# A change to a kernel

A Trainium2 kernel in raw Bass. Each change is traced through the code before it is run; then its result is given, and at the end why.

## The inputs

The reference program's inputs, by name, type and shape:

~~~text
L0_attn_resid: float32 [4, 512, 512]
L0_attn_Wq: float32 [512, 512]
L0_attn_Wk: float32 [512, 128]
L0_attn_Wv: float32 [512, 128]
L0_attn_Wo: float32 [512, 512]
L0_ffn_W_gate: float32 [1376, 512]
L0_ffn_W_up: float32 [1376, 512]
L0_ffn_W_down: float32 [512, 1376]
~~~

## The kernel

This version passes the check below. Parts that the changes do not touch are left out, as marked.

~~~python
from contextlib import ExitStack
import concourse.bass as bass
from concourse import mybir
F32 = mybir.dt.float32
F32R = mybir.dt.float32r
BF16 = mybir.dt.bfloat16
AXIS = mybir.AxisListType
ALU = mybir.AluOpType
ACT = mybir.ActivationFunctionType
P = 128
B, T, D = 4, 512, 512
NKV, GROUP, DH = 8, 4, 16
F = 1376
TT, KC = T // P, D // P
QT = D // P
KVW = NKV * DH
FT = -(-F // P)
FW = [min(P, F - P * f) for f in range(FT)]
SCALE = float(DH) ** -0.5
EPS = 1e-5
MASKED = -1.0e30
CHUNK_N = [T - P * c for c in range(TT)]
CHUNK_AT = [sum(CHUNK_N[:c]) for c in range(TT + 1)]
HEADS_OF = [2 if 2 * n <= T else 1 for n in CHUNK_N]
BANK_AT = [sum(GROUP // h for h in HEADS_OF[:i]) for i in range(TT + 1)]
BANKS_OF = BANK_AT[TT]
S_BANKS = 3
ROWS = 3 * DH
PAIR = 2 * ROWS
# ... lines 30 to 38 stand in the diff
    number, n = {}, 0
    for s in range(TT * NKV):
        if s % TT == 0:
            number[s] = n
            n += 1
        elif s in slots:
# ... lines 45 to 47 left out
UNIT_NO, UNITS = unit_numbers(UNIT_SLOT)
PRE_DENSE = KC + N_ROPE + 1
PRE_UNITS = PRE_DENSE + 1
# ... lines 51 to 57 stand in the diff
        def psum(name, shape):
            return ctx.enter_context(nc.psum_tensor(name, shape, F32))
        def sem(name):
            return ctx.enter_context(nc.semaphore(name))
        ident = sb("ident", [P, P])
        ident_b = sb("ident_b", [P, P], BF16)
        mask_q = sb("mask_q", [P, 2, P], BF16)
        mask_k = sb("mask_k", [P, 2, P], BF16)
        half = sb("half", [P, TT])
# ... lines 67 to 73 stand in the diff
        stats = sb("stats", [P, TT, 6])
        mean_var = sb("mean_var", [P, TT, 2])
        var_eps = sb("var_eps", [P, TT])
        rstd = sb("rstd", [P, TT])
        xn = sb("xn", [P, TT, D])
# ... lines 79 to 84 left out
        v_next = sb("v_next", [P, TT, KVW])
        v_ones = sb("v_ones", [P, TT, NKV, 2 * DH])
        q_rows = [sb(f"q_rows{r}", [PAIR_M, GROUP, T]) for r in range(RING)]
        k_rows = [sb(f"k_rows{r}", [PAIR_M, T]) for r in range(RING)]
        m_raw = sb("m_raw", [P, 2, TT * GROUP])
        m_parts = sb("m_parts", [P, 2, TT, 2, GROUP])
# ... lines 91 to 96 stand in the diff
        ps_d = psum("ps_d", [P, T])
        def dense_bank(unit):
            if isinstance(unit, int) and unit < PRE_DENSE and unit % PRE_BANKS:
# ... lines 100 to 108 left out
        raw_copied = sem("raw_copied")
# ... lines 110 to 128 left out
        m_split = sem("m_split")
        m_staged = [sem(f"m_staged{r}") for r in range(2)]
        scores_t_ready = sem("scores_t_ready")
# ... lines 132 to 137 stand in the diff
        block = ctx.enter_context(nc.Block())
        @block.sync
        def _(sp):
            sp.dma_start(x_in[:], d["x"][0].rearrange("(t p) n -> p t n", p=P)).then_inc(x_loaded, DMA)
            for at, name, width in ((0, "wq", D), (D, "wk", KVW), (D + KVW, "wv", KVW)):
                sp.dma_start(w_raw[:, :, at:at + width],
# ... lines 144 to 146 left out
            for name in ("wo", "wg", "wu", "wd"):
                sp.dma_start(d[name + "_raw"], d[name]).then_inc(raw_copied, DMA)
            def store_rotated(b, k):
                sp.wait_ge(r_lo_ready, N_ROPE * b + k + 1)
                to = d["k_parts"][b] if k == 0 else d["q_parts"][b, P // DH * (k - 1):P // DH * k]
                for part, tile in enumerate((r_hi, r_lo, r_hi) if k == 0 else (r_hi, r_hi, r_lo)):
                    sp.dma_start(to[:, part], tile[:, k % 2, :].bitcast(F32)).then_inc(r_stored[k], DMA)
            def stage_rows(b, g, n):
                used = BANKS_OF * (n - RING + 1)
                if not isinstance(used, int):
# ... lines 157 to 161 left out
                if positive(used):
                    sp.wait_ge(scores_t_ready, used)
                r = g % RING
                heads = d["q_parts"][b, GROUP * g:GROUP * (g + 1)].rearrange("(i s) p w t -> s (p w) i t", s=2)
                for s in range(2):
                    sp.dma_start(q_rows[r][ROWS * s:ROWS * (s + 1), s:GROUP:2, :], heads[s]
# ... lines 168 to 171 left out
            def stage_max(g, unit):
                sp.wait_ge(dense_evacuated, unit + 1)
                sp.dma_start(q_rows[g % RING][PAIR:PAIR_M], m_t[g % 2][:]).then_inc(m_staged[g % 2], DMA)
# ... lines 175 to 180 stand in the diff
                    sp.dma_start(x_in[:], d["x"][b + 1].rearrange("(t p) n -> p t n", p=P)).then_inc(x_loaded, DMA)
                for slot in range(TT * NKV):
                    g, i = slot // TT, slot % TT
                    unit0 = UNITS * b + PRE_UNITS
                    if i == 1 and (has_next or g < NKV - 1):
                        stage_max(g + 1, unit0 + (UNIT_NO[slot - 1] if has_next else g))
                    if i == 1 and g >= 1:
# ... lines 188 to 197 stand in the diff
                store_rotated(0, k)
                if k in (1, 2):
# ... lines 200 to 203 left out
            with sp.Fori(1, B - 1) as b:
                iteration(b, True)
# ... lines 206 to 212 stand in the diff
        def _(pool):
            pool.memset(half[:], -0.5)
# ... lines 215 to 236 left out
            def rotate(b, k, unit):
                r = k % 2
                pool.wait_ge(dense_evacuated, unit + 1)
                nc.gpsimd.tensor_tensor(rot_s[:, r], rot_s[:, r], sin[:], ALU.mult).then_inc(rope_sin, 1)
# ... lines 241 to 252 left out
        def _(act):
            def xt_high(unit, kc):
                act.wait_ge(dense_ready, unit + 1)
                nc.scalar.copy(xt_hi[:, kc], dense_bank(unit)).then_inc(xt_hi_ready, 1)
            def rotated_high(b, k):
# ... lines 258 to 262 left out
                nc.scalar.copy(r_hi[:, k % 2], rot_c[:, k % 2]).then_inc(r_hi_ready, 1)
            def v_evacuate(unit):
                act.wait_ge(dense_ready, unit + 1)
                act.wait_ge(dense_evacuated, unit)
                nc.scalar.copy(v_next[:].rearrange("p t n -> p (t n)"), dense_bank(unit)).then_inc(dense_evacuated, 1)
            def v_place(b, unit):
                act.wait_ge(dense_evacuated, unit + 1)
                nc.scalar.copy(v_ones[:, :, :, 0:DH].rearrange("p t h w -> p (t h) w"),
                               v_next[:].rearrange("p t (h w) -> p (t h) w", w=DH)).then_inc(v_ready, 1)
            def max_evacuate(b, g, unit):
                act.wait_ge(dense_ready, unit + 1)
                if not isinstance(b, int) or b >= 1 or g >= 2:
                    act.wait_ge(m_staged[g % 2], DMA * (NKV // 2 * b + g // 2))
                nc.scalar.copy(m_t[g % 2][:], ps_d[0:2 * GROUP, :]).then_inc(dense_evacuated, 1)
            def exponentials(b, g, c):
                heads = HEADS_OF[c]
                for u in range(GROUP // heads):
                    n = BANKS_OF * (NKV * b + g) + BANK_AT[c] + u
                    if c == 0 and u == 0:
                        if positive(NKV * b + max(g - 1, 0)):
                            act.wait_ge(pv_done, NKV * b + max(g - 1, 0))
                    act.wait_ge(scores_t_ready, n + 1)
                    nc.scalar.activation(
                        probs[:, g % 2, heads * u:heads * (u + 1), CHUNK_AT[c]:CHUNK_AT[c + 1]],
                        ps_t[:, (BANK_AT[c] + u) % S_BANKS, 0:heads * CHUNK_N[c]].rearrange("p (j t) -> p j t", j=heads),
                        ACT.Exp, scale=SCALE).then_inc(exp_done, 1)
            def o_evacuate(b, g):
                act.wait_ge(pv_done, NKV * b + g + 1)
                if positive(NKV // 2 * b + g // 2):
                    act.wait_ge(o_stored[g % 2], DMA * (NKV // 2 * b + g // 2))
                nc.scalar.copy(o_sb[:, g % 2], ps_o[:]).then_inc(o_evacuated, 1)
            def iteration(b, has_next):
# ... lines 295 to 302 stand in the diff
                    if has_next and kind == "V":
# ... lines 304 to 313 stand in the diff
            act.wait_ge(w_loaded, 3 * DMA)
            for c in range(KC):
                nc.scalar.copy(w_hi[:, c], w_raw[:, c]).then_inc(w_hi_ready, 1)
# ... lines 317 to 323 left out
            max_evacuate(0, 0, PRE_UNITS - 1)
            iteration(0, True)
            with act.Fori(1, B - 1) as b:
                iteration(b, True)
            iteration(B - 1, False)
        @block.vector
        def _(dve):
            swap = [(p + DH // 2) % DH + DH * (p // DH) for p in range(32)]
# ... lines 332 to 337 left out
            def layernorm_apply(b, t):
                dve.wait_ge(rstd_ready, b + 1)
                nc.vector.tensor_scalar(xn[:, t], x_in[:, t], mean_var[:, t, 0:1], rstd[:, t:t + 1],
                                        ALU.subtract, ALU.mult).then_inc(xn_ready, 1)
            def xt_low(b, kc, unit):
                dve.wait_ge(xt_hi_ready, KC * b + kc + 1)
                nc.vector.tensor_tensor(xt_lo[:, kc], dense_bank(unit), xt_hi[:, kc].bitcast(F32),
                                        ALU.subtract).then_inc(dense_evacuated, 1)
# ... lines 346 to 355 left out
            def rotated_low(b, k):
                r = k % 2
                dve.wait_ge(r_hi_ready, N_ROPE * b + k + 1)
                nc.vector.tensor_tensor(r_lo[:, r], rot_c[:, r], r_hi[:, r].bitcast(F32),
                                        ALU.subtract).then_inc(r_lo_ready, 1)
            def row_max(n, g, i, between=()):
                heads, width = HEADS_OF[i], CHUNK_N[i]
                for u in range(GROUP // heads):
                    at = GROUP * (TT - 1 - i) + heads * u
                    dve.wait_ge(scores_ready, BANKS_OF * n + BANK_AT[i] + u + 1)
                    nc.vector.tensor_reduce(
                        out=m_raw[:, g % 2, at:at + heads], op=ALU.max, axis=AXIS.X,
                        in_=ps_s[:, (BANK_AT[i] + u) % S_BANKS, 0:heads * width].rearrange("p (j t) -> p j t", j=heads)
# ... lines 369 to 371 left out
            def split_max(n, g):
                r = g % 2
                raw = m_raw[:, r, :].rearrange("p (q j) -> p q j", j=GROUP)
                hi = m_parts[:, r, :, 0, :]
                lo = m_parts[:, r, :, 1, :]
                dve.wait_ge(max_done, BANKS_OF * (n + 1))
# ... lines 378 to 383 stand in the diff
                if kind == "T":
                    work.append(lambda: xt_low(b + 1, k, unit0 + UNIT_NO[slot - 1]))
                elif kind == "R":
                    work += [lambda: rope_cos(b + 1, k, unit0 + UNIT_NO[slot - 1]), lambda: rope_swap(k, unit0 + UNIT_NO[slot - 1])]
                kind, split = UNIT_SLOT.get(slot - LO_AFTER, "--")
                if kind == "R":
                    work.append(lambda: rotated_low(b + 1, split))
                if slot == MEAN_SLOT:
                    work.append(layernorm_mean)
                for at, step in ((STATS_SLOT, layernorm_stats), (APPLY_SLOT, layernorm_apply)):
                    if 0 <= slot - at < TT // 2:
                        for t in range(2 * (slot - at), 2 * (slot - at) + 2):
                            work.append(lambda step=step, t=t: step(b + 1, t))
                return work
            def iteration(b, has_next):
                unit0 = UNITS * b + PRE_UNITS
                for slot in range(TT * NKV):
                    g, i = slot // TT, slot % TT
# ... lines 402 to 412 stand in the diff
            for t in range(TT):
                layernorm_stats(0, t)
# ... lines 415 to 418 left out
            for c in range(KC):
                dve.wait_ge(w_hi_ready, c + 1)
                nc.vector.tensor_tensor(w_lo[:, c], w_raw[:, c], w_hi[:, c].bitcast(F32),
                                        ALU.subtract).then_inc(w_split, 1)
# ... lines 423 to 442 left out
        def _(pe):
# ... lines 444 to 449 left out
            def transposed_x(b, kc, unit, t):
                if t == 0:
                    pe.wait_ge(xn_ready, TT * (b + 1))
                bank_free(unit, t)
                mm = nc.tensor.transpose(dense_bank(unit)[:, P * t:P * (t + 1)], xn[:, t, P * kc:P * (kc + 1)], ident[:])
                if t == TT - 1:
                    mm.then_inc(dense_ready, 1)
            def project(k, unit, c):
                at = D if k == 0 else P * (k - 1)
# ... lines 459 to 482 left out
            def scores(b, g, i, j):
                n = NKV * b + g
                r, q = g % RING, TT - 1 - i
                heads, width = HEADS_OF[i], CHUNK_N[i]
                u, place = j // heads, j % heads
                if i == 0 and j == 0:
                    pe.wait_ge(rows_staged[r], ROW_DMAS * (NKV // RING * b + g // RING + 1))
# ... lines 490 to 499 left out
            def transposed_max(n, g, unit):
                pe.wait_ge(m_split, n + 1)
                bank_free(unit, 0)
                for q in range(TT):
                    mm = nc.tensor.transpose(ps_d[0:2 * GROUP, P * q:P * (q + 1)],
                                             m_parts[:, g % 2, q].rearrange("p w j -> p (w j)"), ident[:])
                mm.then_inc(dense_ready, 1)
            def scores_t(b, g, c, j):
                n = NKV * b + g
                r = g % RING
                heads, width = HEADS_OF[c], CHUNK_N[c]
                u, place = j // heads, j % heads
                if c == 0 and j == 0:
                    pe.wait_ge(m_staged[g % 2], DMA * (NKV // 2 * b + g // 2 + 1))
# ... lines 514 to 516 left out
                bank = ps_t[:, (BANK_AT[c] + u) % S_BANKS, 0:heads * width].rearrange("p (j t) -> p j t", j=heads)
# ... lines 518 to 522 left out
            def weighted_v(b, g, c):
                n = NKV * b + g
                pe.wait_ge(exp_done, BANKS_OF * n + BANK_AT[c + 1])
                if c == 0:
                    if positive(n):
# ... lines 528 to 530 left out
                for j in range(GROUP):
                    mm = nc.tensor.matmul(ps_o[32 * j:32 * j + 2 * DH, P * c:T], v_ones[:, c, g, :],
                                          probs[:, g % 2, j, CHUNK_AT[c]:CHUNK_AT[c + 1]],
# ... lines 534 to 536 left out
            def iteration(b, has_next):
                unit0 = UNITS * b + PRE_UNITS
                for slot in range(TT * NKV):
                    g, i = slot // TT, slot % TT
                    kind, k = UNIT_SLOT.get(slot, "--") if has_next else "--"
                    for j in range(GROUP):
                        if has_next or g < NKV - 2:
                            scores(b, g + 2, i, j)
                        scores_t(b, g, i, j)
                        if j == 2 and i >= 1:
# ... lines 547 to 556 stand in the diff
                kind = "T" if unit < KC else "R" if unit < KC + N_ROPE else "V"
                if unit == KC:
                    pe.wait_ge(w_split, KC)
                for piece in range(4):
                    dense(0, kind, unit - KC if kind == "R" else unit, unit, piece)
            for g in range(2):
                for i in range(TT):
                    for j in range(GROUP):
# ... lines 565 to 567 left out
            with pe.Fori(1, B - 1) as b:
                iteration(b, True)
            iteration(B - 1, False)
WO_SLOT = 3
def ring_units(has_next):
    units = []
    for f in range(FT):
        units += [("gate", f), ("up", f)]
        if has_next and 0 <= f - WO_SLOT < TT:
            units.append(("wo", f - WO_SLOT))
    if has_next:
        units += [("T", kc) for kc in range(KC)]
    return {u: n for n, u in enumerate(units)}
BANKS = 4
RING_PRE = {u: n for n, u in enumerate([("wo", t) for t in range(TT)] + [("T", c) for c in range(KC)])}
# ... lines 583 to 608 stand in the diff
        rstd = sb("rstd2", [P, 1])
        xt = [sb(f"x2t_{p}", [P, KC, T], F32R) for p in ("hi", "lo")]
        h = sb("h", [P, 2, T])
        h_parts = [sb(f"h_{p}", [P, 2, T], F32R) for p in ("hi", "lo")]
        bank = [ctx.enter_context(nc.psum_tensor(f"bank{k}", [P, T], F32)) for k in range(BANKS)]
# ... lines 614 to 633 stand in the diff
        ln_stats = sem("ln2_stats")
        ln_mean = sem("ln2_mean")
# ... lines 636 to 647 left out
        down_done = sem("down_done")
        y_loaded = sem("y_loaded")
# ... lines 650 to 668 stand in the diff
                    sp.dma_start(w[1][:, :, P * f:P * f + m].bitcast(F32),
# ... lines 670 to 723 stand in the diff
            with sp.Fori(1, B - 1) as b:
                iteration(b, True)
            iteration(B - 1, False)
            sp.wait_ge(y_stored, TT * DMA * B)
            sp.wait_ge(x1_stored, TT * DMA * B)
        @block.gpsimd
        def _(pool):
# ... lines 731 to 737 left out
            with pool.Fori(0, B * TT) as n:
# ... lines 739 to 743 left out
        def _(act):
            def split_ffn_hi(f):
                act.wait_ge(ffn_loaded[f], W_DMAS)
                m = FW[f]
                for w in (wg, wu):
# ... lines 749 to 759 stand in the diff
            def iteration(b, has_next):
                units = RING_FULL if has_next else RING_LAST
                first = isinstance(b, int) and b == 0
                for f in range(FT):
# ... lines 764 to 767 left out
                    nc.scalar.activation(h[0:m, r], bank[units["gate", f] % BANKS][0:m, :], ACT.Silu
# ... lines 769 to 771 left out
                        act.wait_ge(down_done, FT * b if f < 2 else n - 1)
                    nc.scalar.copy(h_parts[0][0:m, r], h[0:m, r]).then_inc(h_hi_ready, 1)
# ... lines 774 to 792 stand in the diff
            with act.Fori(1, B - 1) as b:
                iteration(b, True)
            iteration(B - 1, False)
        @block.vector
        def _(dve):
            def split_ffn_lo(f):
                m = FW[f]
                for k, w in enumerate((wg, wu)):
                    at = P * f
                    dve.wait_ge(ffn_hi_ready, 3 * f + k + 1)
                    nc.vector.tensor_tensor(w[1][:, :, at:at + m], w[1][:, :, at:at + m].bitcast(F32),
                                            w[0][:, :, at:at + m].bitcast(F32), ALU.subtract).then_inc(ffn_split, 1)
# ... lines 805 to 823 stand in the diff
                dve.wait_ge(x1_ready, n + 1)
                nc.vector.bn_stats(stats[:], xn[:, t]).then_inc(ln_stats, 1)
            def mean():
                nc.vector.bn_aggr(mean_var[:], stats[:]).then_inc(ln_mean, 1)
            def normalise(n, t):
                dve.wait_ge(rstd_ready, n + 1)
                dve.wait_ge(x1_stored, DMA * (n + 1))
                nc.vector.tensor_scalar(xn[:, t], xn[:, t], mean_var[:, 0:1], rstd[:, 0:1], ALU.subtract,
                                        ALU.mult).then_inc(xn_ready, 1)
            def xt_lo(b, kc, units):
                k = units["T", kc] % BANKS
                dve.wait_ge(xt_hi_ready, KC * b + kc + 1)
                nc.vector.tensor_tensor(xt[1][:, kc], bank[k][:], xt[0][:, kc].bitcast(F32),
                                        ALU.subtract).then_inc(xt_ready, 1)
            def iteration(b, has_next):
                units = RING_FULL if has_next else RING_LAST
                first = isinstance(b, int) and b == 0
                for f in range(FT):
                    n, m, r = FT * b + f, FW[f], f % 2
                    stats_of = f - WO_SLOT - 2
                    normalised = has_next and 0 <= stats_of < TT
# ... lines 845 to 848 left out
                    nc.vector.tensor_tensor(h[0:m, r], h[0:m, r], bank[units["up", f] % BANKS][0:m, :],
                                            ALU.mult).then_inc(h_ready, 1)
# ... lines 851 to 853 left out
                    nc.vector.tensor_tensor(h_parts[1][0:m, r], h[0:m, r], h_parts[0][0:m, r].bitcast(F32),
                                            ALU.subtract).then_inc(h_lo_ready, 1)
                    if first and f + 2 < FT:
                        split_ffn_lo(f + 2)
                    if normalised:
                        normalise(TT * (b + 1) + stats_of, stats_of)
                    if has_next:
                        t = f - WO_SLOT + 1
# ... lines 862 to 869 stand in the diff
                dve.wait_ge(y_loaded, DMA * (b + 1))
# ... lines 871 to 890 stand in the diff
            for kc in range(KC):
                xt_lo(0, kc, RING_PRE)
            iteration(0, True)
            with dve.Fori(1, B - 1) as b:
                iteration(b, True)
            iteration(B - 1, False)
        @block.tensor
        def _(pe):
            PRODUCTS = ((0, 0), (0, 1), (1, 0))
            def three_products(out, weights, moving, chunks):
                for c in range(chunks):
                    for n, (w, m) in enumerate(PRODUCTS):
                        mm = nc.tensor.matmul(out, weights(w, c), moving(m, c), start=(c == 0 and n == 0),
                                              stop=(c == chunks - 1 and n == 2))
                return mm
            def wait_bank(unit, units, b):
                order = list(units)
                if unit >= BANKS:
                    name, t = order[unit - BANKS]
                    wait_read(name, t, b, units)
                elif units is not RING_PRE:
                    k = unit % BANKS
                    if isinstance(b, int) and b == 0:
                        name, t = list(RING_PRE)[len(RING_PRE) - BANKS + k]
                    else:
                        name, t = [u for u, q in RING_FULL.items() if q % BANKS == k][-1]
                    wait_read(name, t, b - 1, None)
            def wait_read(name, t, b, units):
# ... lines 919 to 921 left out
                elif name == "up":
                    pe.wait_ge(h_ready, FT * b + t + 1)
                elif name == "wo":
                    pe.wait_ge(x1_ready, TT * (b + ahead) + t + 1)
                else:
# ... lines 927 to 935 stand in the diff
                pe.wait_ge(xn_ready, TT * (b + 1))
                wait_bank(unit, units, at)
                for t in range(TT):
                    mm = nc.tensor.transpose(bank[unit % BANKS][:, P * t:P * (t + 1)],
                                             xn[:, t, P * kc:P * (kc + 1)], ident[:])
                mm.then_inc(xt_done, 1)
            def down(b, f):
                n, m, r = FT * b + f, FW[f], f % 2
                pe.wait_ge(h_lo_ready, n + 1)
                if f == 0 and (not isinstance(b, int) or b > 0):
                    pe.wait_ge(y_evacuated, TT * b)
                for t in range(TT):
                    for k, (w, p) in enumerate(PRODUCTS):
                        mm = nc.tensor.matmul(ps_y[:, t], h_parts[w][0:m, r, P * t:P * (t + 1)], wd[p][0:m, f, :],
                                              start=(f == 0 and k == 0), stop=(f == FT - 1 and k == 2))
                mm.then_inc(down_done, 1)
            def iteration(b, has_next):
                units = RING_FULL if has_next else RING_LAST
                first = isinstance(b, int) and b == 0
                pe.wait_ge(xt_ready, KC * (b + 1))
                for f in range(FT):
# ... lines 957 to 959 left out
                    for name, w, ready in (("gate", wg, gate_ready), ("up", wu, up_ready)):
                        unit = units[name, f]
                        wait_bank(unit, units, b)
                        three_products(bank[unit % BANKS][0:m, :], lambda q, c: w[q][:, c, P * f:P * f + m],
                                       lambda q, c: xt[q][:, c, :], KC).then_inc(ready, 1)
                    if has_next and 0 <= f - WO_SLOT < TT:
                        project_out(b + 1, f - WO_SLOT, units, b)
                    if f >= 1:
                        down(b, f - 1)
                if has_next:
                    for kc in range(KC):
# ... lines 971 to 977 stand in the diff
                transposed_x(0, kc, RING_PRE, 0)
            iteration(0, True)
            with pe.Fori(1, B - 1) as b:
# ... lines 981 to 988 stand in the diff
    theta, factor, lo, hi, length = 500000.0, 32.0, 1.0, 4.0, 1024
    at = np.arange(0, DH, 2, dtype=f) / f(DH)
    freq = f(1.0 / (2.0 * np.pi)) * np.power(f(theta), -at)
    low, high = f(lo / length), f(hi / length)
    scaled = np.where(freq < low, freq / f(factor), freq)
    smooth = np.clip((f(length) * freq - f(lo)) / f(hi - lo), f(0), f(1))
# ... lines 995 to 998 left out
    heads = P // DH
    return (np.tile(np.concatenate([cos, cos]), (heads, 1)).astype(f),
            np.tile(np.concatenate([-sin, sin]), (heads, 1)).astype(f))
# ... lines 1002 to 1016 left out
    for name, shape in (("q_parts", (B, D // DH, 3, DH, T)), ("k_parts", (B, NKV, 3, DH, T)),
                        ("o", (B, NKV, P, T)), ("inverse", (B, NKV * GROUP, T)), ("x1", (B, T, D)), ("wo_raw", (D, D)), ("wg_raw", (D, F)),
                        ("wu_raw", (D, F)), ("wd_raw", (F, D))):
# ... lines 1020 to 1024 left out
~~~

## The check

Each version is built for the chip and then run in the instruction-level simulator with its race detector on. The run must end, and the outputs must be finite and agree with the reference within bounds. A version can fail by a data race, a semaphore race, a deadlock, NaN or inf, wrong values, a read of memory that it has not written, or a refusal by the build. The simulator fills memory that was never written with NaN and refuses most reads of bytes that still belong to an earlier tile.

## Change 1, to the kernel above

~~~diff
--- before.py
+++ after.py
@@ -30,9 +30,14 @@
 PAIR_M = PAIR + 2
 RING = 4
 DMA = 16
+MAX_LATE = False
+MAX_AFTER, T_AFTER = 2, 1
 STATS_SLOT, MEAN_SLOT, APPLY_SLOT = 2, 4, 5
-UNIT_SLOT = {7: ("T", 0), 9: ("T", 1), 11: ("T", 2), 13: ("T", 3), 15: ("R", 0), 17: ("R", 1),
-             19: ("R", 2), 21: ("V", 0), 23: ("R", 3), 26: ("R", 4)}
+UNIT_SLOT = {7: ("T", 0), 9: ("T", 1), 10: ("T", 2), 11: ("T", 3), 13: ("R", 0), 15: ("R", 1),
+             18: ("R", 2), 21: ("V", 0), 23: ("R", 3), 26: ("R", 4)}
+SUMS_SLOT, INVERSE_SLOT = 2, 8
+WO_LOAD, RESIDUAL_LOAD, O_LOAD, WO_HI, WO_LO = 10, 14, (18, 20, 25), 14, 18
+SCALE_SLOTS, CTX_HI, CTX_LO = (22, 26), 23, 24
 HI_AFTER, LO_AFTER = 3, 4
 N_ROPE = 1 + QT
 def unit_numbers(slots):
@@ -51,7 +56,50 @@
 PRE_BANKS = 1 + S_BANKS
 def positive(count):
     return not isinstance(count, int) or count > 0
-def phase_1(nc, d):
+class Handover:
+    def __init__(self, nc, ctx):
+        def sb(name, shape, dt=F32):
+            return ctx.enter_context(nc.sbuf_tensor(name, shape, dt))
+        def sem(name):
+            return ctx.enter_context(nc.semaphore(name))
+        self.wo = [sb(f"wo_{p}", [P, KC, D], F32R) for p in ("hi", "lo")]
+        self.o_in = sb("o_in", [P, 2, QT, P])
+        self.inverse = sb("inverse", [P, 2, QT, P])
+        self.x_res = sb("x_res", [P, 2, D])
+        self.ctx = [sb(f"ctx_{p}", [P, QT, P], F32R) for p in ("hi", "lo")]
+        self.ctx_scaled = sem("ctx_scaled")
+        self.ctx_hi_ready = sem("ctx_hi_ready")
+        self.ctx_lo_ready = sem("ctx_lo_ready")
+        self.wo_loaded = sem("wo_loaded")
+        self.wo_hi_ready = sem("wo_hi_ready")
+        self.wo_split = sem("wo_split")
+        self.o_loaded = [sem(f"o_loaded{r}") for r in range(2)]
+        self.xres_loaded = [sem(f"xres_loaded{r}") for r in range(2)]
+def load_o(sp, d, to, b, t):
+    o = d["o"][b].rearrange("g (j s w) t -> s (g j) w t", j=GROUP, s=2)[0]
+    for c in range(KC):
+        heads, at = slice(P // DH * c, P // DH * (c + 1)), slice(P * t, P * (t + 1))
+        sp.dma_start(to.o_in[:, t % 2, c], o[heads, :, at]).then_inc(to.o_loaded[t % 2], DMA)
+        sp.dma_start(to.inverse[:, t % 2, c], d["inverse"][b, heads, at].unsqueeze(1).broadcast_to(
+            [P // DH, DH, P])).then_inc(to.o_loaded[t % 2], DMA)
+def load_residual(sp, d, to, b, t):
+    sp.dma_start(to.x_res[:, t % 2], d["x"][b, P * t:P * (t + 1)]).then_inc(to.xres_loaded[t % 2], DMA)
+def scale_ctx(dve, to, b, t):
+    r = t % 2
+    dve.wait_ge(to.o_loaded[r], 2 * KC * DMA * (TT // 2 * b + t // 2 + 1))
+    dve.tensor_tensor(to.o_in[:, r], to.o_in[:, r], to.inverse[:, r], ALU.mult).then_inc(to.ctx_scaled, 1)
+def ctx_high(act, to, b, t, parts):
+    act.wait_ge(to.ctx_scaled, TT * b + t + 1)
+    act.copy(parts[0][:], to.o_in[:, t % 2]).then_inc(to.ctx_hi_ready, 1)
+def ctx_low(dve, to, b, t, parts):
+    dve.wait_ge(to.ctx_hi_ready, TT * b + t + 1)
+    dve.tensor_tensor(parts[1][:], to.o_in[:, t % 2], parts[0][:].bitcast(F32), ALU.subtract
+                      ).then_inc(to.ctx_lo_ready, 1)
+def row_sums(d, b):
+    return d["o"][b].rearrange("g (j s w) (k t) -> s w (g j) k t", j=GROUP, s=2, k=TT)[1, 0]
+def row_inverses(d, b):
+    return d["inverse"][b].rearrange("h (k t) -> (h k) t", k=TT)
+def phase_1(nc, d, to):
     with ExitStack() as ctx:
         def sb(name, shape, dt=F32):
             return ctx.enter_context(nc.sbuf_tensor(name, shape, dt))
@@ -67,7 +115,6 @@
         eps = sb("eps", [P, TT])
         cos = sb("cos", [P, T])
         sin = sb("sin", [P, T])
-        w_raw = sb("w_raw", [P, KC, D + 2 * KVW])
         w_hi = sb("w_hi", [P, KC, D + 2 * KVW], F32R)
         w_lo = sb("w_lo", [P, KC, D + 2 * KVW], F32R)
         x_in = sb("x_in", [P, TT, D])
@@ -91,6 +138,8 @@
         m_t = [sb(f"m_t{r}", [2 * GROUP, T]) for r in range(2)]
         probs = sb("probs", [P, 2, GROUP, CHUNK_AT[TT]])
         o_sb = sb("o_sb", [P, 2, T])
+        sums = sb("sums", [P, P])
+        w_raw = probs[:].rearrange("p r j t -> p (r j t)")[:, 0:KC * (D + 2 * KVW)].rearrange("p (c n) -> p c n", c=KC)
         ps_s = psum("ps_s", [P, S_BANKS, T])
         ps_t = psum("ps_t", [P, S_BANKS, T])
         ps_o = psum("ps_o", [P, T])
@@ -132,6 +181,9 @@
         exp_done = sem("exp_done")
         pv_done = sem("pv_done")
         o_evacuated = sem("o_evacuated")
+        sums_loaded = sem("sums_loaded")
+        inverse_ready = sem("inverse_ready")
+        inverse_stored = sem("inverse_stored")
         o_stored = [sem(f"o_stored{r}") for r in range(2)]
         R_STORE = 3 * DMA
         ROW_DMAS = 4 * DMA
@@ -175,6 +227,28 @@
             def store_o(b, g):
                 sp.wait_ge(o_evacuated, NKV * b + g + 1)
                 sp.dma_start(d["o"][b, g], o_sb[:, g % 2, :]).then_inc(o_stored[g % 2], DMA)
+            def load_sums(b):
+                for stored in o_stored:
+                    sp.wait_ge(stored, DMA * NKV // 2 * (b + 1))
+                sp.dma_start(sums[:], row_sums(d, b)).then_inc(sums_loaded, DMA)
+            def store_inverse(b):
+                sp.wait_ge(inverse_ready, b + 1)
+                sp.dma_start(row_inverses(d, b), sums[:]).then_inc(inverse_stored, DMA)
+            def prepare_phase_2(slot):
+                if slot == WO_LOAD:
+                    sp.wait_ge(raw_copied, 4 * DMA)
+                    sp.dma_start(to.wo[1][:].bitcast(F32), d["wo_raw"].rearrange("(c p) n -> p c n", p=P)
+                                 ).then_inc(to.wo_loaded, DMA)
+                if slot == RESIDUAL_LOAD:
+                    load_residual(sp, d, to, 0, 0)
+                    load_residual(sp, d, to, 0, 1)
+                if slot in O_LOAD:
+                    t = O_LOAD.index(slot)
+                    if t == 0:
+                        sp.wait_ge(inverse_stored, (B - 1) * DMA)
+                    if t == 2:
+                        sp.wait_ge(to.ctx_lo_ready, 1)
+                    load_o(sp, d, to, 0, t)
             def iteration(b, has_next):
                 if has_next:
                     sp.wait_ge(xn_ready, TT * (b + 1))
@@ -188,10 +262,16 @@
                         store_o(b, g - 1)
                     if has_next and UNIT_SLOT.get(slot - LO_AFTER, "-")[0] == "R":
                         store_rotated(b + 1, UNIT_SLOT[slot - LO_AFTER][1])
-                    if i == 2 and g + 3 < NKV:
+                    if i == 1 and g + 3 < NKV:
                         stage_rows(b, g + 3, NKV * b + g + 3)
-                    if i == 2 and g + 3 >= NKV and has_next:
+                    if i == 1 and g + 3 >= NKV and has_next:
                         stage_rows(b + 1, g + 3 - NKV, NKV * b + g + 3)
+                    if positive(b) and slot == SUMS_SLOT:
+                        load_sums(b - 1)
+                    if positive(b) and slot == INVERSE_SLOT + 1:
+                        store_inverse(b - 1)
+                    if not has_next:
+                        prepare_phase_2(slot)
                 store_o(b, NKV - 1)
             sp.wait_ge(rows_cleared, 2 * RING)
             for k in range(N_ROPE):
@@ -206,7 +286,6 @@
             iteration(B - 1, False)
             for stored in o_stored:
                 sp.wait_ge(stored, DMA * NKV // 2 * B)
-            sp.wait_ge(raw_copied, 4 * DMA)
             for stored in r_stored:
                 sp.wait_ge(stored, R_STORE * B)
         @block.gpsimd
@@ -295,8 +374,6 @@
                 unit0 = UNITS * b + PRE_UNITS
                 for slot in range(TT * NKV):
                     g, i = slot // TT, slot % TT
-                    if i == 1 and (has_next or g < NKV - 1):
-                        max_evacuate(b, g + 1, unit0 + (UNIT_NO[slot - 1] if has_next else g))
                     kind, k = UNIT_SLOT.get(slot - 1, "--")
                     if has_next and kind == "T":
                         xt_high(unit0 + UNIT_NO[slot - 1], k)
@@ -304,10 +381,20 @@
                         v_evacuate(unit0 + UNIT_NO[slot - 1])
                     if i == 1 and g >= 1:
                         o_evacuate(b, g - 1)
+                    if MAX_LATE and i == 1 and (has_next or g < NKV - 1):
+                        max_evacuate(b, g + 1, unit0 + (UNIT_NO[slot - 1] if has_next else g))
                     exponentials(b, g, i)
+                    if not MAX_LATE and i == 0 and (has_next or g < NKV - 1):
+                        max_evacuate(b, g + 1, unit0 + (UNIT_NO[slot] if has_next else g))
                     kind, k = UNIT_SLOT.get(slot - HI_AFTER, "--")
                     if has_next and kind == "R":
                         rotated_high(b + 1, k)
+                    if not has_next and slot == CTX_HI:
+                        ctx_high(act, to, 0, 0, to.ctx)
+                    if not has_next and WO_HI <= slot < WO_HI + KC:
+                        c = slot - WO_HI
+                        act.wait_ge(to.wo_loaded, DMA)
+                        nc.scalar.copy(to.wo[0][:, c], to.wo[1][:, c].bitcast(F32)).then_inc(to.wo_hi_ready, 1)
                 o_evacuate(b, NKV - 1)
                 if has_next:
                     v_place(b, unit0 + UNIT_NO[[s for s, u in UNIT_SLOT.items() if u[0] == "V"][0]])
@@ -378,6 +465,15 @@
                 nc.vector.tensor_copy(hi.bitcast(F32R), raw).then_inc(m_hi_ready, 1)
                 dve.wait_ge(m_hi_ready, n + 1)
                 nc.vector.tensor_tensor(lo.bitcast(F32R), raw, hi, ALU.subtract).then_inc(m_split, 1)
+            def invert_sums(b):
+                dve.wait_ge(sums_loaded, DMA * (b + 1))
+                if positive(b):
+                    dve.wait_ge(inverse_stored, DMA * b)
+                nc.vector.reciprocal(sums[:], sums[:]).then_inc(inverse_ready, 1)
+            def split_wo(c):
+                dve.wait_ge(to.wo_hi_ready, c + 1)
+                nc.vector.tensor_tensor(to.wo[1][:, c], to.wo[1][:, c].bitcast(F32), to.wo[0][:, c].bitcast(F32),
+                                        ALU.subtract).then_inc(to.wo_split, 1)
             def other_work(b, slot, unit0):
                 work = []
                 kind, k = UNIT_SLOT.get(slot - 1, "--")
@@ -402,11 +498,20 @@
                     if has_next and slot == MEAN_SLOT:
                         dve.wait_ge(ln_stats, TT * (b + 2))
                     others = other_work(b, slot, unit0) if has_next else []
+                    if positive(b) and slot == INVERSE_SLOT:
+                        others.append(lambda: invert_sums(b - 1))
+                    if not has_next and WO_LO <= slot < WO_LO + KC:
+                        others.append(lambda: split_wo(slot - WO_LO))
+                    if not has_next and slot == CTX_LO:
+                        others.append(lambda: ctx_low(dve, to, 0, 0, to.ctx))
+                    if not has_next and slot in SCALE_SLOTS:
+                        others.append(lambda: scale_ctx(dve, to, 0, SCALE_SLOTS.index(slot)))
                     if has_next or g < NKV - 2:
                         row_max(NKV * b + g + 2, g, i, others)
+                        others = others[GROUP // HEADS_OF[i]:]
                         if i == TT - 1:
                             split_max(NKV * b + g + 2, g)
-                    for work in others[GROUP // HEADS_OF[i]:]:
+                    for work in others:
                         work()
             for r in range(RING):
                 nc.vector.memset(k_rows[r][PAIR:PAIR_M], -1.0).then_inc(rows_cleared, 1)
@@ -547,10 +652,13 @@
                             weighted_v(b, g, i - 1)
                         elif j == 2 and g >= 1:
                             weighted_v(b, g - 1, TT - 1)
-                        if kind != "-":
+                        if i == 0 and j == MAX_AFTER and (has_next or g < NKV - 1):
+                            transposed_max(NKV * b + g + 1, g + 1, unit0 + (UNIT_NO[slot] if has_next else g))
+                        if kind == "T" and j == T_AFTER:
+                            for t in range(TT):
+                                transposed_x(b + 1, k, unit0 + UNIT_NO[slot], t)
+                        elif kind in ("R", "V"):
                             dense(b + 1, kind, k, unit0 + UNIT_NO[slot], j)
-                    if i == 0 and (has_next or g < NKV - 1):
-                        transposed_max(NKV * b + g + 1, g + 1, unit0 + (UNIT_NO[slot] if has_next else g))
                 weighted_v(b, NKV - 1, TT - 1)
             pe.wait_ge(consts_ready, 1)
             for unit in range(KC + N_ROPE + 1):
@@ -583,26 +691,22 @@
 RING_FULL = ring_units(True)
 RING_LAST = ring_units(False)
 assert len(RING_PRE) % BANKS == 0
-def phase_2(nc, d):
+def phase_2(nc, d, to):
     with ExitStack() as ctx:
         def sb(name, shape, dt=F32):
             return ctx.enter_context(nc.sbuf_tensor(name, shape, dt))
         def sem(name):
             return ctx.enter_context(nc.semaphore(name))
-        wo = [sb(f"wo_{p}", [P, KC, D], F32R) for p in ("hi", "lo")]
         wg = [sb(f"wg_{p}", [P, KC, F], F32R) for p in ("hi", "lo")]
         wu = [sb(f"wu_{p}", [P, KC, F], F32R) for p in ("hi", "lo")]
         wd = [sb(f"wd_{p}", [P, FT, D], F32R) for p in ("hi", "lo")]
         ident = sb("ident2", [P, P])
         half = sb("half2", [P, 1])
         eps = sb("eps2", [P, 1])
-        o_in = sb("o_in", [P, 2, QT, P])
-        inverse = sb("inverse", [P, 2, QT, P])
-        ctx_t = [sb(f"ctx_{p}", [P, QT, P], F32R) for p in ("hi", "lo")]
-        x_res = sb("x_res", [P, 2, D])
+        wo, o_in, inverse, x_res = to.wo, to.o_in, to.inverse, to.x_res
         xn = sb("xn2", [P, TT, D])
         y = sb("y", [P, TT, D])
-        sums = y[:, 0:B, 0:P]
+        sums = y[:, 0, 0:P]
         stats = sb("stats2", [P, 6])
         mean_var = sb("mean_var2", [P, 2])
         var_eps = sb("var_eps2", [P, 1])
@@ -614,20 +718,12 @@
         ps_y = ctx.enter_context(nc.psum_tensor("ps_y", [P, TT, D], F32))
         ident_step = sem("ident_step")
         ident_ready = sem("ident_ready")
-        wo_loaded = sem("wo_loaded")
-        wo_hi_ready = sem("wo_hi_ready")
-        wo_split = sem("wo_split")
         ffn_loaded = [sem(f"ffn_loaded{f}") for f in range(FT)]
         ffn_hi_ready = sem("ffn_hi_ready")
         ffn_split = sem("ffn_split")
-        o_loaded = [sem(f"o_loaded{r}") for r in range(2)]
-        sums_loaded = sem("sums_loaded")
-        inverse_stored = sem("inverse_stored")
-        xres_loaded = [sem(f"xres_loaded{r}") for r in range(2)]
+        sums_loaded = sem("sums2_loaded")
+        inverse_stored = sem("inverse2_stored")
         recip_done = sem("recip_done")
-        ctx_scaled = sem("ctx_scaled")
-        ctx_hi_ready = sem("ctx_hi_ready")
-        ctx_lo_ready = sem("ctx_lo_ready")
         wo_done = sem("wo_done")
         x1_ready = sem("x1_ready")
         x1_stored = sem("x1_stored")
@@ -650,19 +746,19 @@
         y_evacuated = sem("y_evacuated")
         y_stored = sem("y_stored")
         W_DMAS = 3 * DMA
+        def ctx_parts(b, t):
+            if isinstance(b, int) and b == 0 and t in (1, 2):
+                return [p[:, t - 1].rearrange("p (c t) -> p c t", c=QT) for p in h_parts]
+            return [p[:] for p in to.ctx]
         block = ctx.enter_context(nc.Block())
         @block.sync
         def _(sp):
-            def load_o(b, t):
-                n = TT * b + t
-                if positive(n - 1):
-                    sp.wait_ge(ctx_lo_ready, n - 1)
-                o = d["o"][b].rearrange("g (j s w) t -> s (g j) w t", j=GROUP, s=2)[0]
-                for c in range(KC):
-                    heads, at = slice(P // DH * c, P // DH * (c + 1)), slice(P * t, P * (t + 1))
-                    sp.dma_start(o_in[:, t % 2, c], o[heads, :, at]).then_inc(o_loaded[t % 2], DMA)
-                    sp.dma_start(inverse[:, t % 2, c], d["inverse"][b, heads, at].unsqueeze(1).broadcast_to(
-                        [P // DH, DH, P])).then_inc(o_loaded[t % 2], DMA)
+            def load_next_o(b, t):
+                sp.wait_ge(to.ctx_lo_ready, TT * b + t - 1)
+                load_o(sp, d, to, b, t)
+            def load_next_residual(b, t):
+                sp.wait_ge(x1_ready, TT * b + t - 1)
+                load_residual(sp, d, to, b, t)
             def load_ffn(f):
                 m = FW[f]
                 for w, name in ((wg, "wg_raw"), (wu, "wu_raw")):
@@ -670,54 +766,39 @@
                                  d[name].rearrange("(c p) n -> p c n", p=P)[:, :, P * f:P * f + m]
                                  ).then_inc(ffn_loaded[f], DMA)
                 sp.dma_start(wd[1][0:m, f].bitcast(F32), d["wd_raw"][P * f:P * f + m]).then_inc(ffn_loaded[f], DMA)
-            def load_residual(b, t):
-                n = TT * b + t
-                if not isinstance(n, int) or n >= 2:
-                    sp.wait_ge(x1_ready, n - 1)
-                sp.dma_start(x_res[:, t % 2], d["x"][b, P * t:P * (t + 1)]).then_inc(xres_loaded[t % 2], DMA)
             def store_x1(b, t):
                 sp.wait_ge(x1_ready, TT * b + t + 1)
                 sp.dma_start(d["x1"][b, P * t:P * (t + 1)], xn[:, t]).then_inc(x1_stored, DMA)
             def iteration(b, has_next):
-                if not isinstance(b, int) or b > 0:
+                if positive(b):
                     sp.wait_ge(y_stored, TT * DMA * b)
+                else:
+                    sp.wait_ge(inverse_stored, DMA)
                 sp.wait_ge(x1_stored, TT * DMA * (b + 1))
                 sp.dma_start(y[:], d["x1"][b].rearrange("(t p) n -> p t n", p=P)).then_inc(y_loaded, DMA)
                 if has_next:
                     for t in range(2):
-                        load_o(b + 1, t)
-                        load_residual(b + 1, t)
+                        load_next_o(b + 1, t)
+                        load_next_residual(b + 1, t)
                     for t in range(TT):
                         if t + 2 < TT:
-                            load_o(b + 1, t + 2)
+                            load_next_o(b + 1, t + 2)
                         store_x1(b + 1, t)
                         if t + 2 < TT:
-                            load_residual(b + 1, t + 2)
+                            load_next_residual(b + 1, t + 2)
                 for t in range(TT):
                     sp.wait_ge(y_evacuated, TT * b + t + 1)
                     sp.dma_start(d["out"][b, P * t:P * (t + 1)], y[:, t]).then_inc(y_stored, DMA)
-            for b in range(B):
-                o = d["o"][b].rearrange("g (j s w) (k t) -> s w (g j) k t", j=GROUP, s=2, k=TT)
-                sp.dma_start(sums[:, b], o[1, 0]).then_inc(sums_loaded, DMA)
-            load_residual(0, 0)
-            load_residual(0, 1)
-            sp.dma_start(wo[1][:].bitcast(F32), d["wo_raw"].rearrange("(c p) n -> p c n", p=P)
-                         ).then_inc(wo_loaded, DMA)
-            sp.wait_ge(recip_done, 1)
-            for b in range(B):
-                sp.dma_start(d["inverse"][b].rearrange("h (k t) -> (h k) t", k=TT), sums[:, b]
-                             ).then_inc(inverse_stored, DMA)
             load_ffn(0)
-            sp.wait_ge(inverse_stored, B * DMA)
-            load_o(0, 0)
-            load_o(0, 1)
+            sp.dma_start(sums, row_sums(d, B - 1)).then_inc(sums_loaded, DMA)
+            load_next_o(0, 3)
             load_ffn(1)
             for t in range(TT):
-                if t + 2 < TT:
-                    load_o(0, t + 2)
                 store_x1(0, t)
                 if t + 2 < TT:
-                    load_residual(0, t + 2)
+                    load_next_residual(0, t + 2)
+            sp.wait_ge(recip_done, 1)
+            sp.dma_start(row_inverses(d, B - 1), sums).then_inc(inverse_stored, DMA)
             for f in range(2, FT):
                 load_ffn(f)
             iteration(0, True)
@@ -749,11 +830,11 @@
                     nc.scalar.copy(w[0][:, :, P * f:P * f + m], w[1][:, :, P * f:P * f + m].bitcast(F32)
                                    ).then_inc(ffn_hi_ready, 1)
                 nc.scalar.copy(wd[0][0:m, f], wd[1][0:m, f].bitcast(F32)).then_inc(ffn_hi_ready, 1)
-            def ctx_hi(n, t):
-                act.wait_ge(ctx_scaled, n + 1)
-                if not isinstance(n, int) or n >= 1:
-                    act.wait_ge(wo_done, n)
-                nc.scalar.copy(ctx_t[0][:], o_in[:, t % 2]).then_inc(ctx_hi_ready, 1)
+            def ctx_hi(b, t):
+                n = TT * b + t
+                if not isinstance(b, int) or b > 0 or t == 3:
+                    act.wait_ge(wo_done, 1 if isinstance(n, int) and n == 3 else n)
+                ctx_high(act, to, b, t, ctx_parts(b, t))
             def xt_hi(b, kc, units):
                 act.wait_ge(xt_done, KC * b + kc + 1)
                 nc.scalar.copy(xt[0][:, kc], bank[units["T", kc] % BANKS][:]).then_inc(xt_hi_ready, 1)
@@ -774,19 +855,15 @@
                     if first and f + 2 < FT:
                         split_ffn_hi(f + 2)
                     if has_next and 0 <= f - WO_SLOT + 1 < TT:
-                        ctx_hi(TT * (b + 1) + f - WO_SLOT + 1, f - WO_SLOT + 1)
+                        ctx_hi(b + 1, f - WO_SLOT + 1)
                 if has_next:
                     for kc in range(KC):
                         xt_hi(b + 1, kc, units)
-            act.wait_ge(wo_loaded, DMA)
-            for c in range(KC):
-                nc.scalar.copy(wo[0][:, c], wo[1][:, c].bitcast(F32)).then_inc(wo_hi_ready, 1)
-            ctx_hi(0, 0)
+            ctx_hi(0, 1)
+            ctx_hi(0, 2)
             split_ffn_hi(0)
-            ctx_hi(1, 1)
+            ctx_hi(0, 3)
             split_ffn_hi(1)
-            ctx_hi(2, 2)
-            ctx_hi(3, 3)
             for kc in range(KC):
                 xt_hi(0, kc, RING_PRE)
             iteration(0, True)
@@ -805,19 +882,10 @@
                 dve.wait_ge(ffn_hi_ready, 3 * f + 3)
                 nc.vector.tensor_tensor(wd[1][0:m, f], wd[1][0:m, f].bitcast(F32), wd[0][0:m, f].bitcast(F32),
                                         ALU.subtract).then_inc(ffn_split, 1)
-            def scale_ctx(b, t):
-                r = t % 2
-                dve.wait_ge(o_loaded[r], 2 * KC * DMA * (TT // 2 * b + t // 2 + 1))
-                nc.vector.tensor_tensor(o_in[:, r], o_in[:, r], inverse[:, r], ALU.mult).then_inc(ctx_scaled, 1)
-            def ctx_lo(b, t):
-                n = TT * b + t
-                dve.wait_ge(ctx_hi_ready, n + 1)
-                nc.vector.tensor_tensor(ctx_t[1][:], o_in[:, t % 2], ctx_t[0][:].bitcast(F32),
-                                        ALU.subtract).then_inc(ctx_lo_ready, 1)
             def residual(b, t, units):
                 n = TT * b + t
                 dve.wait_ge(wo_done, n + 1)
-                dve.wait_ge(xres_loaded[t % 2], DMA * (TT // 2 * b + t // 2 + 1))
+                dve.wait_ge(to.xres_loaded[t % 2], DMA * (TT // 2 * b + t // 2 + 1))
                 k = units["wo", t] % BANKS
                 nc.vector.tensor_tensor(xn[:, t], bank[k][:], x_res[:, t % 2], ALU.add
                                         ).then_inc(x1_ready, 1)
@@ -862,8 +930,8 @@
                         if 0 <= t - 2 < TT:
                             residual(b + 1, t - 2, units)
                         if 0 <= t < TT:
-                            scale_ctx(b + 1, t)
-                            ctx_lo(b + 1, t)
+                            scale_ctx(dve, to, b + 1, t)
+                            ctx_low(dve, to, b + 1, t, ctx_parts(b + 1, t))
                 if has_next:
                     for kc in range(KC):
                         xt_lo(b + 1, kc, units)
@@ -871,20 +939,20 @@
                 dve.wait_ge(down_done, FT * (b + 1))
                 for t in range(TT):
                     nc.vector.tensor_tensor(y[:, t], ps_y[:, t], y[:, t], ALU.add).then_inc(y_evacuated, 1)
-            dve.wait_ge(sums_loaded, B * DMA)
-            nc.vector.reciprocal(sums, sums).then_inc(recip_done, 1)
-            for c in range(KC):
-                dve.wait_ge(wo_hi_ready, c + 1)
-                nc.vector.tensor_tensor(wo[1][:, c], wo[1][:, c].bitcast(F32), wo[0][:, c].bitcast(F32),
-                                        ALU.subtract).then_inc(wo_split, 1)
-            scale_ctx(0, 0)
+            ctx_low(dve, to, 0, 1, ctx_parts(0, 1))
+            scale_ctx(dve, to, 0, 2)
+            ctx_low(dve, to, 0, 2, ctx_parts(0, 2))
+            split_ffn_lo(0)
             for t in range(TT):
-                ctx_lo(0, t)
-                if t + 1 < TT:
-                    scale_ctx(0, t + 1)
-                if t < 2:
-                    split_ffn_lo(t)
+                if t == 1:
+                    scale_ctx(dve, to, 0, 3)
+                    ctx_low(dve, to, 0, 3, ctx_parts(0, 3))
+                if t == 2:
+                    dve.wait_ge(sums_loaded, DMA)
+                    nc.vector.reciprocal(sums, sums).then_inc(recip_done, 1)
                 residual(0, t, RING_PRE)
+                if t == 3:
+                    split_ffn_lo(1)
                 dve.wait_ge(ln_stats, t + 1)
                 mean()
                 normalise(t, t)
@@ -927,9 +995,9 @@
                     pe.wait_ge(xt_ready, KC * (b + ahead) + t + 1)
             def project_out(b, t, units, at):
                 unit = units["wo", t]
-                pe.wait_ge(ctx_lo_ready, TT * b + t + 1)
+                pe.wait_ge(to.ctx_lo_ready, TT * b + t + 1)
                 wait_bank(unit, units, at)
-                three_products(bank[unit % BANKS][:], lambda w, c: ctx_t[w][:, c, :], lambda m, c: wo[m][:, c, :],
+                three_products(bank[unit % BANKS][:], lambda w, c: ctx_parts(b, t)[w][:, c, :], lambda m, c: wo[m][:, c, :],
                                KC).then_inc(wo_done, 1)
             def transposed_x(b, kc, units, at):
                 unit = units["T", kc]
@@ -971,7 +1039,7 @@
                         transposed_x(b + 1, kc, units, b)
                 down(b, FT - 1)
             pe.wait_ge(ident_ready, 1)
-            pe.wait_ge(wo_split, KC)
+            pe.wait_ge(to.wo_split, KC)
             for t in range(TT):
                 project_out(0, t, RING_PRE, 0)
             for kc in range(KC):
@@ -981,8 +1049,10 @@
                 iteration(b, True)
             iteration(B - 1, False)
 def build(nc, d):
-    phase_1(nc, d)
-    phase_2(nc, d)
+    with ExitStack() as ctx:
+        handover = Handover(nc, ctx)
+        phase_1(nc, d, handover)
+        phase_2(nc, d, handover)
 def rope_tables():
     import numpy as np
     f = np.float32
~~~

### Trace

1. The diff, in order.
- Constants: T/R/V slots move to 7, 9, 10, 11, 13, 15, 18, 21, 23, 26. Slots for wo, residual, o, sums and inverse are added.
- `Handover`: wo, o_in, inverse, x_res, ctx and their semaphores now live across both phases, with shared helpers.
- Phase 1 buffers: `w_raw` becomes a view of `probs`. `sums` [P, P] and three semaphores are new.
- SP: `load_sums` at slot 2, `store_inverse` at slot 9, `prepare_phase_2` in the last batch. `stage_rows` moves to i == 1, and the raw_copied wait moves.
- ACT: `max_evacuate` moves to i == 0. ctx and wo high copies are added.
- DVE: `invert_sums`, `split_wo`, and batch 0 context work are added.
- PE: `transposed_max` runs at j == 2, and all T transposes at j == 1.
- Phase 2: handover operands are used, `h_parts` is borrowed for t = 1, 2, only batch 3's sums remain, and the prologue is reordered.

2. Unit numbering. No new key is a multiple of 4, so each dense or max slot keeps its own number and the count stays 8 + 10 = 18. At slot 8, j == 2, `transposed_max` waits for the slot 7 unit. Does that wait cycle? ACT runs `xt_high` first at slot 8, and DVE has xt_low as the first `others` item, beside row_max whose scores for j = 0 are already issued. At slot 16 the R work uses two items, with scores for j = 0 and 1 issued. At slot 9, T needs max unit 8, which ACT evacuates after the exponentials of slot 8; PE has issued those scores. Slots 10, 11 and 12 repeat the pattern. No cycle appears.

3. `dense_evacuated` has several incrementing engines. Could two of them meet one wait? `max_evacuate` waits `dense_ready, unit + 1`, and PE produced that only after `bank_free(unit)`. The increments stay chained by unit in the steady state.

4. Rotations. R0 to R4 have their low parts at slots 17, 19, 22, 27, 30, and SP stores them at the same slots. `stage_rows(b+1, 0)` at slot 21 needs k = 0 and k = 1, stored at 17 and 19. Slot 29 takes group 2 and needs k = 2, stored at 22. At i == 1 its `used` is BANKS_OF * (NKV*b + g), the end of group g-1, which owned that ring slot. Its r_stored wait is in left-out lines. The earlier move introduces no missing producer.

5. `w_raw` in `probs`: 4 * 768 = 3072 floats, against 2 * 4 * 1280 = 10240. Can an exponential overwrite weights still being split? PE waits `w_split, KC` at unit KC, before any scores_t, and ACT waits scores_t_ready. The low split waited for the high copy. That chain covers both readers.

6. Space. Phase 2 holds the same tensors as before: 88064 + 45056 + 512 + 8192 + 8192 + 16384 + 4096 + 8192 + 32768 = 211456 bytes plus small tiles, below about 208 KiB. Phase 1 gains 32768 + 512 and loses 12288. Its left-out declarations prevent an exact total; the nameable ones leave it near 210 KB. No printed line shows an overflow.

7. Last-batch preparation. wo load at slot 10, high copies at 14 to 17, low at 18 to 21. `load_o` for t = 0 at slot 18 waits inverse_stored = 48, so the inverses of batches 0 to 2 have landed. Scale 22, high 23, low 24, and the t = 2 reload at 25 waits ctx_lo_ready 1. The lambdas run within their own slot, and `others` is cut by the number already run. This closes on those waits.

8. Phase 2 prologue. t = 1 and 2 write the two halves of `h_parts`; t = 3 rewrites ctx after wo_done 1, and its o_in half was released by `ctx_lo_ready` 2. The first FFN writes to h_parts follow h_ready from up matmuls that PE issues after every project_out. `sums` in y is stored before y is loaded, through `sp.wait_ge(inverse_stored, DMA)`. All ordered.

9. The phase 1 `sums` tile is single. Who guards its reload? The lines are:
`sp.dma_start(sums[:], row_sums(d, b)).then_inc(sums_loaded, DMA)`
`sp.dma_start(row_inverses(d, b), sums[:]).then_inc(inverse_stored, DMA)`
Iteration 1: slot 2 loads sums of batch 0, slot 8 inverts, slot 9 starts store_inverse(0), which reads `sums`. Iteration 2, slot 2: load_sums(1) waits only for both o_stored at DMA * 4 * 2 = 128, then writes `sums`. Iteration 3 does the same against store_inverse(1).

10. Does any other wait carry inverse_stored to SP by then? `invert_sums(1)` has `dve.wait_ge(inverse_stored, DMA * b)` with 16, but it runs at slot 8 of iteration 2, after sums_loaded reaches 32, so after the overwriting DMA. SP's only own wait on it is at slot 18 of the last batch. The reload therefore has no completion wait behind the reading DMA.

11. Could queue order close it? The Trainium skill's DMA page says nothing orders DMAs across the 16 engines, and names the completion semaphore as the ordering an author has. It also says that within one queue of one engine a later completion implies earlier reads have finished. store_o DMAs issued after store_inverse are waited for at slot 2, so on hardware the reads are probably finished if both use the same engines. That is an inference from engine assignment, not a semaphore edge on `inverse_stored`. A detector that follows semaphores would see a read and a write of the same 128 by 128 floats unordered.

12. Weighing. Slots, aliasing, handover and last-batch preparation each close on a printed wait. The exposed place is `sums`: store_inverse(b-2) read against load_sums(b-1) write, with the guard placed on DVE after the load. A data race report is the expected first failure, in batch 2. The doubt is whether the detector credits queue order; if it does, the remaining code points to a pass.

Verdict before the run: it fails with a data race (chance of passing: 38 in 100).

### Result

The version passed the check.

## Why change 1 passed

A near version deadlocked:

~~~text
DeadlockException: Deadlock detected!
simulate(): machine quiescent with 43 timeline(s) still parked — deadlock:
  core 0 I-1886: parked on SemWait { wait: SyncWait { sync_type: semaphore, id: 100, ant_name: Some("ctx_scaled"), wait_mode: sem_ge_imm, wait_value: Some(1), wait_reg: None }, receive_overhead_ns: 8 }
  core 0 I-6426: parked on SemWait { wait: SyncWait { sync_type: semaphore, id: 148, ant_name: Some("exp_done"), wait_mode: sem_ge_imm, wait_value: Some(371), wait_reg: None }, receive_overhead_ns: 29 }
[cut]
~~~

From that version to this one (the hunks that bear on the fault; 6 others are left out):

~~~diff
--- before.py
+++ after.py
@@ -36,6 +37,6 @@
              18: ("R", 2), 21: ("V", 0), 23: ("R", 3), 26: ("R", 4)}
 SUMS_SLOT, INVERSE_SLOT = 2, 8
-WO_LOAD, RESIDUAL_LOAD, O_LOAD, WO_HI, WO_LO = 10, 14, (18, 22), 16, 20
-SCALE_SLOTS, CTX_HI, CTX_LO = (25, 27), 26, 27
+WO_LOAD, RESIDUAL_LOAD, O_LOAD, WO_HI, WO_LO = 10, 14, (18, 20, 25), 14, 18
+SCALE_SLOTS, CTX_HI, CTX_LO = (22, 26), 23, 24
 HI_AFTER, LO_AFTER = 3, 4
 N_ROPE = 1 + QT
@@ -502,7 +509,8 @@
                     if has_next or g < NKV - 2:
                         row_max(NKV * b + g + 2, g, i, others)
+                        others = others[GROUP // HEADS_OF[i]:]
                         if i == TT - 1:
                             split_max(NKV * b + g + 2, g)
-                    for work in others[GROUP // HEADS_OF[i]:]:
+                    for work in others:
                         work()
             for r in range(RING):
~~~

The place most likely to break was the DVE work list in the last batch. `row_max` runs the first `GROUP // HEADS_OF[i]` items of `others`, but for `has_next` false it is called only when `g < NKV - 2`, up to slot 23. The change puts `ctx_low` at slot 24 and the second `scale_ctx` at slot 26, where no `row_max` runs. `others = others[GROUP // HEADS_OF[i]:]` now stands inside that branch, so `for work in others:` still runs them.

The near version sliced unconditionally. Its `scale_ctx` at slot 25 was the only item, and `[4:]` dropped it. Nothing raised `ctx_scaled`, so ACT parked in `ctx_high` at slot 26 on value 1. By then ACT had done 12 * 30 + 10 = 370 exponentials, and another instruction, likely a PE `scores_t`, needed 371. These counts fit the message exactly. Slot numbers alone would not cure it: with 22, 24 and 26, the items at 24 and 26 would still be dropped (not run). The rule comes from the code.

The `sums` reload is also covered. `load_sums` waits for all of that batch's `store_o` DMAs, most issued after `store_inverse` on the same SP queue. Each has 128 rows on both sides, hence 16 engines. The Trainium skill's DMA page says a later completion there implies earlier reads finished.

On a chip. No chip run of this version is shown, and a pass in the simulator leaves that open.

The trace in hindsight. Steps 10 to 12 went wrong. Step 11 found the closing rule, then called it "an inference from engine assignment, not a semaphore edge" and assumed the detector would ignore it. The printed shapes settle the assignment: `sums[:]` to `row_inverses` and `o_sb` to `d["o"][b, g]` both lead with 128, so the Trainium skill gives 16 engines each, and `load_sums` waits for the later stores' full counts. Step 10's "no completion wait behind the reading DMA" is true only of `inverse_stored`. The pass fits this ordering, though it does not show how the detector reasons.

Step 7 crossed the real risk with "`others` is cut by the number already run". It did not test slots 24 and 26, where that number is zero, and never contrasted the old unconditional slice. Taking g = 6 with `g < NKV - 2` false would have shown why the slice had to move. The space sum, the exponential sizes and the `o_stored` value of 128 recount correctly.

To carry over. When a change adds work to a list whose first items a conditional call consumes, check the iterations where that call is skipped. For a buffer reused by DMAs, check whether a waited later DMA on the same queue and engines already proves the earlier read finished.
